# A change to a kernel

A Trainium2 kernel in raw Bass. Each change is traced through the code before it is run; then its result is given, and at the end why.

## The inputs

The reference program's inputs, by name, type and shape:

~~~text
x: float32 [8, 128, 128]
ctx_1024: float32 [8, 77, 128]
mask_1x1xSxS2_bk1: bool [1, 1, 128, 77]
L0_attn_ln_gamma: float32 [128]
L0_attn_ln_beta: float32 [128]
L0_attn_w_qkv: float32 [128, 384]
L0_attn_b_qkv: float32 [384]
L0_attn_w_out: float32 [128, 128]
L0_attn_b_out: float32 [128]
L0_xattn_Wq: float32 [128, 128]
L0_xattn_Wkv: float32 [128, 256]
L0_xattn_Wp: float32 [128, 128]
L0_xattn_bp: float32 [128]
L0_xattn_ln_g: float32 [8]
L0_xattn_ln_b: float32 [8]
L0_ffn_gate_w: float32 [8, 128]
L0_ffn_down_w: float32 [8, 64, 128]
L0_ffn_down_b: float32 [8, 64]
L0_ffn_up_w: float32 [8, 128, 64]
L0_ffn_up_b: float32 [8, 128]
L1_attn_ln_w: float32 [128]
L1_attn_ln_b: float32 [128]
L1_attn_r_w1: float32 [128, 64]
L1_attn_r_b1: float32 [64]
L1_attn_r_w2: float32 [64, 1]
L1_attn_r_b2: float32 [1]
L1_attn_Wq: float32 [128, 128]
L1_attn_bq: float32 [128]
L1_attn_Wk: float32 [128, 128]
L1_attn_bk: float32 [128]
L1_attn_Wv: float32 [128, 128]
L1_attn_bv: float32 [128]
L1_attn_Wo: float32 [128, 128]
L1_attn_bo: float32 [128]
L1_attn_in_w: float32 [128, 512]
L1_attn_conv_w: float32 [256, 4]
L1_attn_conv_b: float32 [256]
L1_attn_xproj_w: float32 [256, 40]
L1_attn_dt_w: float32 [8, 256]
L1_attn_dt_b: float32 [256]
L1_attn_A_log: float32 [256, 16]
L1_attn_Dp: float32 [256]
L1_attn_out_w: float32 [256, 128]
L1_xattn_W_q: float32 [128, 128]
L1_xattn_W_k: float32 [128, 128]
L1_xattn_W_v: float32 [128, 128]
L1_xattn_W_o: float32 [128, 128]
L1_ffn_gate_w: float32 [128, 8]
L1_ffn_Wg: float32 [8, 128, 256]
L1_ffn_Wu: float32 [8, 128, 256]
L1_ffn_Wd: float32 [8, 256, 128]
~~~

## The kernel

This version passes the check below. Parts that the changes do not touch are left out, as marked.

~~~python
from contextlib import ExitStack
import math
import numpy as np
import concourse.bass as bass
from concourse import mybir
F32 = mybir.dt.float32
BF16 = mybir.dt.bfloat16
U8 = mybir.dt.uint8
ALU = mybir.AluOpType
ACT = mybir.ActivationFunctionType
AX = mybir.AxisListType
B, T, D = 8, 128, 128
H, HD = 16, 8
G = 4
J = H // G
NU = B * G
NC = 77
VW = 32
HB = B // 2
E0, BN = 8, 64
KSEL = T // 4
TS = T - KSEL
DC, DS, DTR = 4, 16, 8
DIN = 2 * D
NH = DIN // 128
E1, IW = 8, 256
NI = IW // 128
EPS = 1e-5
MASKED = -1e30
K_PARTS = [(0, 32), (32, 64), (64, 96)] + [(n, n + 8) for n in range(96, B * H, 8)]
class Ring:
    def __init__(self, banks, full, copied, jobs):
        self.banks, self.full, self.copied, self.jobs = banks, full, copied, jobs
        self.index = {name: n for n, name in enumerate(jobs)}
        self.filled = self.emptied = 0
    def fill(self, pe, name):
        n, size = self.filled, len(self.banks)
        assert self.jobs[n] == name, (self.jobs[n], name)
        if n >= size:
            pe.wait_ge(self.copied, n - size + 1)
        self.filled += 1
        return self.banks[n % size]
    def take(self, reader, name):
        n = self.emptied
        assert self.jobs[n] == name, (self.jobs[n], name)
        reader.wait_ge(self.full, n + 1)
        self.emptied += 1
        return self.banks[n % len(self.banks)]
    def wait_copied(self, eng, *names):
        eng.wait_ge(self.copied, max(self.index[n] for n in names) + 1)
    def drain(self, pe):
        if self.filled:
            pe.wait_ge(self.copied, self.filled)
class Count:
    def __init__(self, sem):
        self.sem, self.n = sem, 0
    def then(self, ins):
        ins.then_inc(self.sem, 1)
        self.n += 1
        return self.n
class Attention:
    def __init__(self, sem, name, nk, scale, kM, V, Wo, XB, Xout, masked=False):
        self.nk, self.scale, self.kM, self.V = nk, scale, kM, V
        self.Wo, self.XB, self.Xout, self.masked = Wo, XB, Xout, masked
# ... lines 65 to 86 left out
ACT_JOBS = (["ctxT.0", "ctxT.1", "x0T.0", "x0T.1", "q1.0", "k1.0", "q1.1", "k1.1"]
# ... lines 88 to 93 left out
DVE_JOBS = (["kv.0", "kv.1", "kv.2", "kv.3", "v1.0", "v1.1", "q2.0", "q2.1"]
            + ["x2T.1", "logits8", "cT", "cexp", "up.0", "up.1", "scol"]
            + ["cumU", "va", "BC.0", "BC.1", "dposA.0", "dposA.1", "dposS.0", "dposS.1", "dl.0", "dl.1", "x5T.1", "logits6"])
def build(nc, a, out):
    ctx = ExitStack()
    with ctx:
        _build(nc, ctx, a, out)
def _build(nc, ctx, a, out):
    def sb(name, shape, dt=F32):
        return ctx.enter_context(nc.sbuf_tensor(name, shape, dt))
    def sem(name):
        return ctx.enter_context(nc.semaphore(name))
    PS = ctx.enter_context(nc.psum_tensor("PS", [128, 8, 512], F32))
    ident = sb("ident", [128, 128])
    identb = sb("identb", [128, 128], BF16)
    before = sb("before", [128, 128])
    after = sb("after", [128, 128])
# ... lines 111 to 114 left out
    part_pick = sb("part_pick", [96, 32], BF16)
    spread8 = sb("spread8", [E0, E0 * BN])
    xprojBC = sb("xprojBC", [128, NH, 3 * 2 * DS])
    earlier = sb("earlier", [8, 8, 8])
# ... lines 119 to 141 left out
    rw1 = sb("rw1", [128, D // 2]); rb1 = sb("rb1", [D // 2, 1]); rw2 = sb("rw2", [D // 2, 1]); rb2 = sb("rb2", [128, 1])
    Wqkvo4 = sb("Wqkvo4", [128, 4, D]); bqk4 = sb("bqk4", [128, 2]); bv4 = sb("bv4", [128, D])
    posbias = sb("posbias", [128, D])
    inw4 = sb("inw4", [128, 2 * DIN]); convw = sb("convw", [128, DIN, DC]); convb = sb("convb", [128, NH])
    convin = sb("convin", [128, DC, DIN])
    xprojT = sb("xprojT", [DTR, NH, 128])
    Wdt = sb("Wdt", [128, NH, DIN])
    xproj = sb("xproj", [128, NH, DTR + 2 * DS]); dtw = sb("dtw", [DTR, DIN]); dtb = sb("dtb", [128, NH])
    Alog = sb("Alog", [128, NH, DS]); Aneg = sb("Aneg", [128, NH, DS]); Dp = sb("Dp", [128, NH])
    outw4 = sb("outw4", [128, NH, D]); diagD = sb("diagD", [128, NH, 128])
    gate6 = sb("gate6", [128, E1])
    X = [sb(f"X{i}", [128, B, D]) for i in range(2)]
    XH = sb("XH", [128, B, D])
    XB = sb("XB", [128, B, D])
    xT = sb("xT", [128, B, T])
    ctxT = sb("ctxT", [128, B, NC])
    qT = sb("qT", [128, B, T])
    qG = sb("qG", [128, 2, G, T])
    big = sb("big", [128, J * B * T + B * H * VW])
# ... lines 161 to 171 left out
    R = sb("R", [128, B, D]); st = sb("st", [128, B, 6]); mv = sb("mv", [128, B, 2]); ve = sb("ve", [128, B]); rstd = sb("rstd", [128, B])
# ... lines 173 to 177 left out
    aring = Ring([0, 1, 2, 3], sem("act_bank_full"), sem("act_bank_copied"), ACT_JOBS)
# ... lines 179 to 182 left out
    def event(name):
        if name not in ev:
            ev[name] = sem(name)
        return ev[name]
# ... lines 187 to 189 left out
    def bank4(i, p=128):
        return PS[0:p, i, :].rearrange("p (b t) -> p b t", b=4)
    x_src = a["x"].rearrange("b t d -> t b d")
    def col(ap):
        return ap.rearrange("(p o) -> p o", o=1)
    def row(ap, p=128):
        return ap.rearrange("(o n) -> o n", o=1).to_broadcast([p, ap.shape[0]])
# ... lines 197 to 233 left out
    def loaded(eng, *keys):
        for k in keys:
            eng.wait_ge(ld[k], need[k])
    def load(eng, *keys):
        for k in keys:
            for dst, src in loads[k]:
                eng.dma_start(dst, src, allow_slow_non_contiguous=True).then_inc(ld[k], 16)
    W768 = B * TS
    du = untransposed[:].rearrange("p (h n) -> p h n", h=NH)
    xc = V2full[:, 0:NH * W768].rearrange("p (h n) -> p h n", h=NH)
    zs = V2full[:, NH * W768:2 * NH * W768].rearrange("p (h n) -> p h n", h=NH)
    delta = big[:, 0:2 * W768].rearrange("p (h n) -> p h n", h=NH)
    def spare(t):
        return t[:].rearrange("p b d -> p (b d)")[:, 0:W768]
    dA = [big[:, (2 + i) * W768:(3 + i) * W768] for i in range(2)] + [spare(X[0])]
    dBu = [big[:, (4 + i) * W768:(5 + i) * W768] for i in range(2)] + [spare(xT)]
    hst = [big[:, (6 + i) * W768:(7 + i) * W768] for i in range(2)] + [spare(sq)]
    hC = [big[:, (8 + i) * W768:(9 + i) * W768] for i in range(2)] + [spare(XB), spare(ctxN)]
    NDA, NDB, NHS, NHC = len(dA), len(dBu), len(hst), len(hC)
    kM2flat = kM2[:].rearrange("p j b n -> p (j b n)")
    Bsb = [kM2flat[:, i * W768:(i + 1) * W768] for i in range(2)]
    Csb = [kM2flat[:, 2 * W768:3 * W768], spare(XH)]
    sp_abs = big[:, 2 * W768:4 * W768].rearrange("p (h n) -> p h n", h=NH)
    sp_exp = big[:, 4 * W768:6 * W768].rearrange("p (h n) -> p h n", h=NH)
    sp_log = big[:, 6 * W768:8 * W768].rearrange("p (h n) -> p h n", h=NH)
    sp_relu = big[:, 8 * W768:10 * W768].rearrange("p (h n) -> p h n", h=NH)
    PADT = DC - 1 + T
    xpT = sb("xpT", [128, B, PADT])
    hrT = big[0:D // 2, 2 * B * T:3 * B * T].rearrange("p (b t) -> p b t", b=B)
    Srow = big[:, 0:B * T].rearrange("p (b t) -> p b t", b=B)
# ... lines 264 to 276 left out
    BC, BC3 = Ebflat[:, 0:W768], Ebflat[:, W768:].bitcast(BF16)[:, 0:W768]
# ... lines 278 to 305 left out
    def _(pool):
        P_ = nc.gpsimd
        def step(ins):
            pool.wait_ge(pool_step.sem, pool_step.then(ins))
        def affine(t, op, pattern, multiplier=1):
            return P_.affine_select(out=t, in_=t, compare_op=op, fill=1.0, base=0, pattern=pattern,
                                    channel_multiplier=multiplier)
# ... lines 313 to 316 left out
        step(P_.memset(eps_col[:], EPS))
        affine(ident[:], ALU.not_equal, [[-1, 128]]).then_inc(const_ready, 1)
        pool.wait_ge(const_ready, 1)
        P_.memset(identb[:], 0.0)
        P_.memset(before[:], 0.0)
# ... lines 322 to 329 left out
        def value_ones(*values):
            for v in values:
                ins = P_.memset(v[:, :, :, HD:VW], 0.0)
            step(ins)
            for v in values:
                ins = P_.memset(v[:, :, :, HD:HD + 1], 1.0)
            ins.then_inc(event("v_ones"), 1)
        powers = Count(ln_rstd)
        def rstds():
            for c in range(2):
                pool.wait_ge(ln_var, powers.n + 1)
                h = slice(c * HB, (c + 1) * HB)
                powers.then(P_.tensor_tensor(out=rstd[:, h], in0=ve[:, h], in1=neg_half[:], op=ALU.pow))
        def attention_pool(at, query_jobs, meanwhile={}, later=None):
            def queries(b):
                aring.wait_copied(pool, query_jobs[b // HB])
                if b >= 2:
                    pool.wait_ge(at.scores_ready, G * (b - 1))
                P_.tensor_tensor(out=qG[:, b % 2], in0=qT[:, b, :].rearrange("p (o t) -> p o t", o=1).to_broadcast([128, G, T]),
                                 in1=groupmask[:].rearrange("p (g o) -> p g o", o=1).to_broadcast([128, G, T]), op=ALU.mult)\
                    .then_inc(at.queries_ready, 1)
# ... lines 351 to 355 left out
            for b in range(B):
                pool.wait_ge(at.eps_ready, b + 1)
                P_.tensor_tensor(out=rstd[:, b:b + 1], in0=ve[:, b:b + 1], in1=neg_half[:, 0:1], op=ALU.pow)\
                    .then_inc(at.rstd_ready, 1)
# ... lines 360 to 363 left out
        def wide(bias):
            return bias[:].rearrange("p (o n) -> p o n", o=1).to_broadcast([128, B, D])
# ... lines 366 to 370 left out
        P_.tensor_tensor(out=spread8[:].rearrange("p (e c) -> p e c", e=E0), in0=spread8[:].rearrange("p (e c) -> p e c", e=E0),
                         in1=ident[0:E0, 0:E0].rearrange("p (e o) -> p e o", o=1).to_broadcast([E0, E0, BN]), op=ALU.mult)
# ... lines 373 to 376 left out
        def key_squares():
            dring.wait_copied(pool, "kv.3")
            P_.tensor_tensor(out=sq[0:NC], in0=qc[0:NC], in1=qc[0:NC], op=ALU.mult).then_inc(event("k_sq"), 1)
        k_parts = iter(K_PARTS)
        def key_rstds():
            if (part := next(k_parts, None)) is None:
                return
            n = slice(*part)
            pool.wait_ge(event("k_ss"), 2)
            P_.tensor_tensor(out=hr1[0:NC, n], in0=hvar[0:NC, n], in1=half_bh[0:NC, 0:n.stop - n.start], op=ALU.pow)\
                .then_inc(event("k_rstd"), 1)
        def residual1():
            loaded(pool, "x0", "x1", "a1")
            step(P_.tensor_tensor(out=XB[:], in0=X[0][:], in1=X[0][:], op=ALU.add))
            P_.tensor_tensor(out=XB[:], in0=XB[:], in1=wide(bo1), op=ALU.add).then_inc(at1.xb_ready, 1)
        def residual2():
            loaded(pool, "l2")
            P_.tensor_tensor(out=XB[:], in0=X[1][:], in1=wide(bp2), op=ALU.add).then_inc(at2.xb_ready, 1)
        pool.wait_ge(event("groupmask"), 1)
        attention_pool(at1, ("q1.0", "q1.1"), {1: key_squares, 2: residual1, 3: key_rstds, 4: key_rstds, 5: key_rstds},
                       key_rstds)
        dring.wait_copied(pool, "q2.0")
        pool.wait_ge(aring.full, aring.index["k2.1"] + 1)
        P_.tensor_tensor(out=sq[:, 0:HB], in0=qc[:, 0:HB], in1=qc[:, 0:HB], op=ALU.mult).then_inc(event("q_sq"), 1)
        pool.wait_ge(at1.x_ready, B)
        attention_pool(at2, ("q2T.0", "q2T.1"), {1: residual2})
        loaded(pool, "ssm")
        for j in range(DC):
            P_.tensor_tensor(out=convin[:, j, :], in0=inw4[:, 0:DIN], in1=convw[:, :, j], op=ALU.mult)
        for k in range(3):
            P_.tensor_copy(xprojBC[:, :, 2 * DS * k:2 * DS * (k + 1)], xproj[:, :, DTR:])
        for h in range(NH):
            ins = P_.tensor_scalar(out=diagD[:, h, :], in0=ident[:], scalar1=Dp[:, h:h + 1], scalar2=None,
                                   op0=ALU.mult)
        ins.then_inc(event("ssm_weights"), 1)
        for c in range(2):
            h = slice(c * HB, (c + 1) * HB)
            pool.wait_ge(event("ve4_ready"), c + 1)
            P_.tensor_tensor(out=rstd4[:, h], in0=ve4[:, h], in1=neg_half[:], op=ALU.pow).then_inc(event("rstd4_ready"), 1)
        for c in range(2):
            h = slice(c * HB, (c + 1) * HB)
            P_.tensor_tensor(out=rstd[:, h], in0=ve[:, h], in1=neg_half[:], op=ALU.pow).then_inc(event("rstd3_ready"), 1)
        pool.wait_ge(event("equal_scores"), 1)
        P_.tensor_tensor(out=eq, in0=eq, in1=before[:].rearrange("p (o t) -> p o t", o=1).to_broadcast([128, B, T]),
                         op=ALU.mult).then_inc(event("equal_earlier"), 1)
        value_ones(V5[:])
        aring.wait_copied(pool, "qa")
        P_.tensor_tensor(out=qGa, in0=qTa.rearrange("p (o b) k -> p o b k", o=1).to_broadcast([128, G, B, KSEL]),
                         in1=groupmask[:].rearrange("p (g o q) -> p g o q", o=1, q=1).to_broadcast([128, G, B, KSEL]),
                         op=ALU.mult).then_inc(event("qa_copies"), 1)
        for n in range(NH * DS - 1):
            s = n // NH
            pool.wait_ge(event("c_copied"), s + 1)
            pool.wait_ge(event("h_ready"), n + 1)
            if n >= NHC:
                pool.wait_ge(event("hC_used"), n - NHC + 1)
            P_.tensor_tensor(out=hC[n % NHC], in0=hst[n % NHS], in1=Csb[s % 2], op=ALU.mult)\
                .then_inc(event("hC_ready"), 1)
        rstds()
        attention_pool(at5, ("q5.0", "q5.1"))
        rstds()
    @block.scalar
    def _(act):
        A_ = nc.scalar.activation
        def step(ins):
            act.wait_ge(act_step.sem, act_step.then(ins))
        def copy_out(name, dst, view, func=ACT.Identity, **kw):
            A_(dst, view(aring.take(act, name)), func, **kw).then_inc(aring.copied, 1)
        def masked(name, dst, view, scale, shift):
            i = aring.take(act, name)
            for j in range(J):
                ins = A_(dst(j), view(i), ACT.Identity, scale=scale[:, j:j + 1],
                         **({"bias": shift[:, j:j + 1]} if shift is not None else {}))
            ins.then_inc(aring.copied, 1)
        def bank_full(i):
            return PS[:, i, :]
        def bank_ctx(i):
            return PS[:, i, 0:HB * NC].rearrange("p (b n) -> p b n", b=HB)
        def half(t, c):
            return t[:, c * HB:(c + 1) * HB, :]
        def attention_scalar(at, between):
            nk = at.nk
            for s in range(-1, NU + 16):
                if 1 <= s <= NU:
                    u = s - 1
                    act.wait_ge(at.probsT_ready, u + 1)
                    if u >= 3:
                        act.wait_ge(at.pv_done, u - 2)
                    A_(PT[0:nk, u % 3, :, :], bank4(3 + u % 2, nk), ACT.Copy).then_inc(at.probsT_copied, 1)
                if s + 1 < NU:
                    u = s + 1
                    act.wait_ge(at.shifted, u + 1)
                    A_(Eb[:, u % 3, :, 0:nk], Eb[:, u % 3, :, 0:nk], ACT.Exp, scale=at.scale).then_inc(at.exp_ready, 1)
                if s >= 6 and (s - 6) % G == 0 and (s - 6) // G < B:
                    b = (s - 6) // G
                    act.wait_ge(at.pv_done, G * b + G)
                    if b:
                        act.wait_ge(at.out_ready, b)
                    A_(outT[:], bank4(5 + b % 2), ACT.Copy).then_inc(at.outT_copied, 1)
                if s >= 12 and (s - 12) % G == 0 and (s - 12) // G < B:
                    b = (s - 12) // G
                    act.wait_ge(at.normedT_ready, b + 1)
                    if b >= 2:
                        act.wait_ge(at.proj_ready, b - 1)
                    A_(oNT[:, b % 2, :], PS[:, 7, 0:128], ACT.Copy).then_inc(at.normedT_copied, 1)
                if s in between:
                    between[s]()
        tables = iter(range(8))
        def table(func):
            k = next(tables)
            A_(table_out[:, k:k + 1], eps_col[:], func)
# ... lines 488 to 499 left out
        def x1_half():
            copy_out("x1T.0", half(xT, 0), bank4)
            copy_out("down3T", down3T[:], bank_full)
        def mixture_weights():
            copy_out("up3T", up3T[:], bank4)
            copy_out("gate3T", gate3T[:], lambda i: PS[:, i, 0:E0])
# ... lines 506 to 508 left out
        def key2_copies(c):
            masked(f"k2.{c}", lambda j: kM2[:, j, c * HB:(c + 1) * HB, :], bank_ctx, sc2, sh2)
        key2_copies(0)
        table(ACT.Sqrt)
        act.wait_ge(event("q_ss"), 1)
        A_(hr0[:], hss[:], ACT.Sqrt, scale=1.0 / HD, bias=eps_col[:]).then_inc(event("q_std"), 1)
        table(ACT.Exp)
        key2_copies(1)
# ... lines 517 to 519 left out
        dring.wait_copied(act, "logits8")
        A_(g8[:], g8[:], ACT.Exp).then_inc(event("gate3_exp"), 1)
        for c in range(2):
            for t in range(4):
# ... lines 524 to 547 left out
        W384 = HB * TS
        def conv_silu(h, c):
            copy_out(f"conv.{h}.{c}", xc[:, h, c * W384:(c + 1) * W384], lambda i: PS[:, i, 0:W384], ACT.Silu,
                     bias=convb[:, h:h + 1])
        conv_silu(0, 0)
        act.wait_ge(event("pa_shifted"), 1)
        A_(Pa, Pa, ACT.Exp, scale=1 / math.sqrt(HD)).then_inc(event("pa_exp"), 1)
        loaded(act, "ssm")
        A_(Aneg[:], Alog[:], ACT.Exp).then_inc(event("a_exp"), 1)
        conv_silu(0, 1)
        for c in range(2):
            conv_silu(1, c)
        for h in range(NH):
            for c in range(2):
                i = aring.take(act, f"delta.{h}.{c}")
                w = slice(c * W384, (c + 1) * W384)
                A_(sp_abs[:, h, w], PS[:, i, 0:W384], ACT.Abs, bias=dtb[:, h:h + 1])
                A_(sp_relu[:, h, w], PS[:, i, 0:W384], ACT.Relu, bias=dtb[:, h:h + 1]).then_inc(aring.copied, 1)
            act.wait_ge(aring.copied, aring.emptied)
            A_(sp_exp[:, h, :], sp_abs[:, h, :], ACT.Exp, scale=-1.0).then_inc(event("sp_exp"), 1)
        for h in range(NH):
            act.wait_ge(event("sp_exp"), h + 1)
            A_(sp_log[:, h, :], sp_exp[:, h, :], ACT.Ln, bias=1.0).then_inc(event("sp_log"), 1)
        table(ACT.Exp)
        for h in range(NH):
            for c in range(2):
                copy_out(f"z.{h}.{c}", zs[:, h, c * W384:(c + 1) * W384], lambda i: PS[:, i, 0:W384], ACT.Copy)
        def decay(n):
            s, h = n // NH, n % NH
            if n < NH:
                act.wait_ge(event("delta_ready"), n + 1)
            if n >= NDA:
                act.wait_ge(event("h_ready"), n - NDA + 1)
            A_(dA[n % NDA].rearrange("p (b t) -> p b t", b=B)[:, :, 1:TS],
               delta[:, h, :].rearrange("p (b t) -> p b t", b=B)[:, :, 1:TS],
               ACT.Exp, scale=Aneg[:, h, s:s + 1]).then_inc(event("dA_ready"), 1)
        def copy_spread(s, ready, copied, bank, dst):
            act.wait_ge(event(ready), s + 1)
            A_(dst[s % 2].rearrange("p (c n) -> p c n", c=2), PS[:, bank:bank + 2, 0:W384], ACT.Copy)\
                .then_inc(event(copied), 1)
        for s in range(DS):
            if s >= 2:
                act.wait_ge(event("dBu_ready"), NH * (s - 1))
            copy_spread(s, "b_ready", "b_copied", 4, Bsb)
            if s == 0:
                for h in range(NH):
                    decay(h)
            if s >= 2:
                act.wait_ge(event("hC_ready"), NH * (s - 1))
            copy_spread(s, "c_ready", "c_copied", 6, Csb)
            if s:
                for h in range(NH):
                    decay(NH * s + h)
        A_(zs[:], zs[:], ACT.Silu).then_inc(event("z_ready"), 1)
        for c in range(2):
            copy_out(f"x4T.{c}", half(xT, c), bank4)
        for c in range(2):
            copy_out(f"q5.{c}", half(qT, c), bank4)
        attention_scalar(at5, {NU + 5: lambda: copy_out("x5T.0", half(xT, 0), bank4)})
        for k in range(E1 * NI * 2):
            if k == NI * 2:
                dring.wait_copied(act, "logits6")
                A_(aff[:], aff[:], ACT.Exp).then_inc(event("aff_exp"), 1)
            act.wait_ge(event("gate_ready"), k + 1)
            if k >= 4:
                act.wait_ge(event("hidden_ready"), k - 3)
            A_(silu6[k % 4], PS[:, k % 2, :], ACT.Silu).then_inc(event("silu_ready"), 1)
    @block.vector
    def _(dve):
        V_ = nc.vector
        def step(ins):
            dve.wait_ge(dve_step.sem, dve_step.then(ins))
        def take(name):
            return dring.take(dve, name)
        def bank_full(i, p=128, n=512):
            return PS[0:p, i, 0:n]
        def half(t, c):
            return t[:, c * HB:(c + 1) * HB, :]
        var_sent = Count(ln_var)
        def norm_stats(src, c):
            for b in range(c * HB, (c + 1) * HB):
                ins = V_.bn_stats(st[:, b, :], src[:, b, :])
            step(ins)
            for b in range(c * HB, (c + 1) * HB):
                ins = V_.bn_aggr(mv[:, b, :], st[:, b, :])
            step(ins)
            var_sent.then(V_.tensor_scalar(ve[:, c * HB:(c + 1) * HB], mv[:, c * HB:(c + 1) * HB, 1], EPS, None, ALU.add))
        def norm_apply(src, dst, done, c):
            norm_apply.taken += 1
            dve.wait_ge(ln_rstd, norm_apply.taken)
            for b in range(c * HB, (c + 1) * HB):
                ins = V_.tensor_scalar(dst[:, b, :], src[:, b, :], mv[:, b, 0:1], rstd[:, b:b + 1],
                                       ALU.subtract, ALU.mult)
            ins.then_inc(event(done), 1)
        norm_apply.taken = 0
        def centre(W, k):
            w = W.rearrange("p (h d) -> p h d", h=H)
            step(V_.tensor_reduce(wmean[:, k, :], w, axis=AX.X, op=ALU.add))
            step(V_.tensor_scalar(wmean[:, k, :], wmean[:, k, :], 1.0 / HD, None, ALU.mult))
            return V_.tensor_tensor(w, w, wmean[:, k, :].rearrange("p (h o) -> p h o", o=1).to_broadcast([128, H, HD]),
                                    ALU.subtract)
        def head_sums(rows, squares, sums):
            dve.wait_ge(event(squares), 1)
            V_.tensor_reduce(hss[0:rows], sq[0:rows].rearrange("p b (h d) -> p (b h) d", d=HD), axis=AX.X,
                             op=ALU.add).then_inc(event(sums), 1)
            dve.wait_ge(event(sums), 1)
            V_.tensor_scalar(hvar[0:rows], hss[0:rows], 1.0 / HD, EPS, ALU.mult, ALU.add).then_inc(event(sums), 1)
            dve.wait_ge(event(sums), 2)
        def head_scale(rows, rstds, done):
            V_.tensor_tensor(sq[0:rows].rearrange("p b (h d) -> p (b h) d", d=HD),
                             qc[0:rows].rearrange("p b (h d) -> p (b h) d", d=HD),
                             rstds[0:rows].rearrange("p (n o) -> p n o", o=1).to_broadcast([rows, B * H, HD]),
                             ALU.mult).then_inc(event(done), 1)
        def attention_vector(at, between):
            nk = at.nk
            def scores(u):
                return PS[:, u % 3, 0:J * nk].rearrange("p (j k) -> p j k", j=J)
# ... lines 665 to 671 left out
                def row_of(lag):
                    b = (s - lag) // G
                    return b if s >= lag and (s - lag) % G == 0 and b < B else None
# ... lines 675 to 721 left out
        def wide(v, shape):
            return v.rearrange("p (b o) -> p b o", o=1).to_broadcast(shape)
# ... lines 724 to 748 left out
        def weights2():
            loaded(dve, "l2")
            centre(Wq2[:], 1).then_inc(event("w2_centred"), 1)
            step(V_.tensor_reduce(dmask[:], ident[:].rearrange("p (h d) -> p d h", d=HD), axis=AX.X, op=ALU.add))
            step(V_.tensor_tensor(gbpick[:], gbrow2[:], dmask[:].rearrange("p (o d) -> p o d", o=1).to_broadcast([128, 2, HD]),
                                  ALU.mult))
            step(V_.tensor_reduce(gb2[:], gbpick[:], axis=AX.X, op=ALU.add))
            V_.tensor_scalar(sc2[:], headmask[:], gb2[:, 0:1], None, ALU.mult)
            V_.tensor_scalar(sh2[:], headmask[:], gb2[:, 1:2], None, ALU.mult).then_inc(event("small2"), 1)
        def weights5():
            loaded(dve, "l5")
            V_.tensor_scalar(maskneg[:], mask8[:], MASKED, None, ALU.mult)
            step(V_.tensor_reduce(nmasked[:], mask8[:], axis=AX.X, op=ALU.add))
            step(V_.tensor_scalar(anykey[:], nmasked[:], float(NC), None, ALU.is_lt))
        def key_variances():
            head_sums(NC, "k_sq", "k_ss")
# ... lines 765 to 876 left out
        W384 = HB * TS
        for c in range(2):
            V_.tensor_copy(BC[:, c * W384:(c + 1) * W384], PS[0:96, take(f"BC.{c}"), 0:W384]).then_inc(dring.copied, 1)
        dve.wait_ge(dring.copied, dring.emptied)
        step(V_.tensor_copy(BCh, BC))
# ... lines 882 to 884 left out
        V_.tensor_copy(BC3[32:64], BCm[32:64])
        V_.tensor_tensor(BC3[64:96], BC[64:96], BCm[64:96], ALU.subtract).then_inc(event("bc_parts"), 1)
        dve.wait_ge(event("a_exp"), 1)
        V_.tensor_scalar(Aneg[:], Aneg[:], -1.0, None, ALU.mult)
# ... lines 889 to 906 left out
        for h in range(NH):
            dve.wait_ge(event("delta_ready"), h + 1)
            V_.tensor_tensor(du[:, h, :], delta[:, h, :], xc[:, h, :], ALU.mult).then_inc(event("du_ready"), 1)
        def scan(m):
            dve.wait_ge(event("dBu_ready"), m + 1)
            dve.wait_ge(event("dA_ready"), m + 1)
            if m >= NHS:
                dve.wait_ge(event("hC_ready"), m - NHS + 1)
            V_.tensor_tensor_scan(hst[m % NHS], dA[m % NDA], dBu[m % NDB], 0.0, ALU.mult, ALU.add)\
                .then_inc(event("h_ready"), 1)
        for n in range(NH * DS):
            s, h = n // NH, n % NH
            dve.wait_ge(event("b_copied"), s + 1)
            if n < NH:
                dve.wait_ge(event("du_ready"), n + 1)
            if n >= NDB:
                dve.wait_ge(event("h_ready"), n - NDB + 1)
            V_.tensor_tensor(dBu[n % NDB], du[:, h, :], Bsb[s % 2], ALU.mult).then_inc(event("dBu_ready"), 1)
            if n >= 1:
                scan(n - 1)
        scan(NH * DS - 1)
        n = NH * DS - 1
        dve.wait_ge(event("c_copied"), DS)
        dve.wait_ge(event("h_ready"), n + 1)
        dve.wait_ge(event("hC_used"), n - NHC + 1)
        V_.tensor_tensor(hC[n % NHC], hst[n % NHS], Csb[(DS - 1) % 2], ALU.mult).then_inc(event("last_hC_ready"), 1)
        V_.tensor_reduce(oaT.rearrange("p n (c q) -> p (n c) q", c=4), oa_heads.rearrange("p (b j) q -> p b q j", j=J),
                         axis=AX.X, op=ALU.add).then_inc(event("oaT_ready"), 1)
        dve.wait_ge(event("z_ready"), 1)
        for h in range(NH):
            dve.wait_ge(event("hC_used"), NH * (DS - 1) + h + 1)
            V_.tensor_tensor(xc[:, h, :].rearrange("p (c n) -> p c n", c=2), PS[:, 2 * h:2 * h + 2, 0:W384],
                             zs[:, h, :].rearrange("p (c n) -> p c n", c=2), ALU.mult).then_inc(event("y_gated"), 1)
        loaded(dve, "bc4")
        for c in range(2):
            V_.tensor_tensor(dpos[TS:T, c * HB:(c + 1) * HB, :],
                             PS[TS:T, take(f"dposA.{c}"), :].rearrange("p (b n) -> p b n", b=HB),
                             posbias[TS:T, :].rearrange("p (o n) -> p o n", o=1).to_broadcast([KSEL, HB, D]),
                             ALU.add).then_inc(dring.copied, 1)
        for c in range(2):
            V_.tensor_copy(dpos[0:TS, c * HB:(c + 1) * HB, :],
                           PS[0:TS, take(f"dposS.{c}"), :].rearrange("p (b n) -> p b n", b=HB)).then_inc(dring.copied, 1)
# ... lines 949 to 956 left out
        attention_vector(at5, {})
        V_.tensor_copy(half(xT, 1), bank4(take("x5T.1"))).then_inc(dring.copied, 1)
        dve.wait_ge(at5.x_ready, B)
        for e in range(E1 + 1):
# ... lines 961 to 997 left out
    def _(pe):
        M_ = nc.tensor.matmul
        def fill(ring, name):
            return ring.fill(pe, name)
        def half(t, c):
            return t[:, c * HB:(c + 1) * HB, :]
        def flat(ap):
            return ap.rearrange("p b t -> p (b t)")
        def transposes(name, srcs, rows, cols, ring=aring):
            i = fill(ring, name)
            for k, src in enumerate(srcs):
                ins = nc.tensor.transpose(PS[0:cols, i, k * rows:(k + 1) * rows], src, ident[0:rows, 0:rows])
            ins.then_inc(ring.full, 1)
        def product(ring, name, lhsT, rhs, rows=128, cols=512):
            i = fill(ring, name)
            M_(PS[0:rows, i, 0:cols], lhsT, rhs, start=True, stop=True).then_inc(ring.full, 1)
        def row_products(ring, name, lhsTs, rhs, rows=128, width=D):
            i = fill(ring, name)
            for k, lhsT in enumerate(lhsTs):
                ins = M_(PS[0:rows, i, k * width:(k + 1) * width], lhsT, rhs, start=True, stop=True)
            ins.then_inc(ring.full, 1)
        def transposed_half(stage, c, X_, ready, per_half, ring=aring):
            pe.wait_ge(ready, per_half * (c + 1))
            transposes(f"{stage}.{c}", [X_[:, b, :] for b in range(c * HB, (c + 1) * HB)], 128, 128, ring)
        def x_transposed(stage, X_, ready, per_half):
            for c in range(2):
                transposed_half(stage, c, X_, ready, per_half)
        def attention_tensor(at, between):
# ... lines 1026 to 1028 left out
            for s in range(-2, NU + 16):
# ... lines 1030 to 1042 left out
                def row_of(lag):
                    b = (s - lag) // G
                    return b if s >= lag and (s - lag) % G == 0 and b < B else None
# ... lines 1046 to 1050 left out
                if (b := row_of(11)) is not None:
                    pe.wait_ge(at.normed, b + 1)
                    if b:
                        pe.wait_ge(at.residual_ready, b)
                    nc.tensor.transpose(PS[:, 7, 0:128], oN[:, b % 2, :], ident[:]).then_inc(at.normedT_ready, 1)
                if (b := row_of(13)) is not None:
                    pe.wait_ge(at.normedT_copied, b + 1)
# ... lines 1058 to 1098 left out
        def x1_half():
            transposed_half("x1T", 0, X[1], at1.x_ready, HB)
            loaded(pe, "l3")
            transposes("down3T", [down3[:, k, :] for k in range(4)], 128, 128)
        def mixture_weights():
            transposes("up3T", [up3[:, 2 * k:2 * k + 2, :].rearrange("p e c -> p (e c)") for k in range(4)], 128, 128)
            transposes("gate3T", [gate3[:]], E0, 128)
# ... lines 1106 to 1118 left out
        def hidden(c, ts):
            if c:
                dring.wait_copied(pe, "x2T.1")
            else:
                aring.wait_copied(pe, "x2T.0")
            for t in ts:
                product(aring, f"hid.{t}.{c}", down3T[:, t * 128:(t + 1) * 128], half(xT, c))
# ... lines 1126 to 1132 left out
        i = fill(dring, "cT")
        nc.tensor.transpose(PS[0:8, i, 0:8], c8[:], ident[0:8, 0:8]).then_inc(dring.full, 1)
        dring.wait_copied(pe, "cT")
        i = fill(dring, "cexp")
# ... lines 1137 to 1189 left out
        W384 = HB * TS
# ... lines 1191 to 1198 left out
        for c in range(2):
            transposes(f"permT.{c}", [Perm[:, b, :] for b in range(c * HB, (c + 1) * HB)], 128, 128)
        def conv(h, c):
            i = fill(aring, f"conv.{h}.{c}")
            for j in range(DC):
                ins = M_(PS[:, i, 0:W384], convin[:, j, 128 * h:128 * h + 128],
                         xpT[:, c * HB:(c + 1) * HB, j:j + TS], start=(j == 0), stop=(j == DC - 1))
            ins.then_inc(aring.full, 1)
# ... lines 1207 to 1217 left out
        for c in range(2):
            conv(1, c)
        aring.wait_copied(pe, "conv.1.1")
        pe.wait_ge(event("pa_shifted"), 1)
        for c in range(2):
# ... lines 1223 to 1240 left out
                    ins = M_(PS[32 * g:32 * g + 32, 4 + c, n * 128:(n + 1) * 128].rearrange("p (j q) -> p j q", j=J),
                             va[r, n, 32 * g:32 * g + 32], PaT[r, 8 * g + 4 * n:8 * g + 4 * n + 4, :], start=True, stop=True)
        ins.then_inc(event("oa_ready"), 1)
        for h in range(NH):
            for c in range(2):
                product(aring, f"z.{h}.{c}", inw4[:, DIN + 128 * h:DIN + 128 * h + 128],
                        xpT[:, c * HB:(c + 1) * HB, DC - 1:DC - 1 + TS], cols=W384)
        pe.wait_ge(event("oa_masked"), 1)
        pe.wait_ge(event("bc_parts"), 1)
        def y_start():
            aring.drain(pe)
            for h in range(NH):
                for c in range(2):
                    M_(PS[:, 2 * h + c, 0:W384], diagD[:, h, :], xc[:, h, c * W384:(c + 1) * W384], start=True, stop=False)
        def spread(s):
            for k, (copied, ready) in enumerate((("b_copied", "b_ready"), ("c_copied", "c_ready"))):
                if s:
                    pe.wait_ge(event(copied), s)
                for c in range(2):
                    ins = M_(PS[:, 4 + 2 * k + c, 0:W384], part_pick[:, DS * k + s:DS * k + s + 1].to_broadcast([96, 128]),
                             BC3[:, c * W384:(c + 1) * W384], start=True, stop=True)
                ins.then_inc(event(ready), 1)
        def accumulate(s):
            for h in range(NH):
                n = NH * s + h
                if n < NH * DS - 1:
                    pe.wait_ge(event("hC_ready"), n + 1)
                else:
                    pe.wait_ge(event("last_hC_ready"), 1)
                for c in range(2):
                    ins = M_(PS[:, 2 * h + c, 0:W384], ident[:], hC[n % NHC][:, c * W384:(c + 1) * W384], start=False,
                             stop=(s == DS - 1))
                ins.then_inc(event("hC_used"), 1)
        for s in range(DS):
            spread(s)
            if s == 0:
                y_start()
            if s >= 2:
                accumulate(s - 2)
        accumulate(DS - 2)
        accumulate(DS - 1)
        pe.wait_ge(event("b_copied"), DS)
        pe.wait_ge(event("c_copied"), DS)
        pe.wait_ge(event("oaT_ready"), 1)
        for c in range(2):
            i = fill(dring, f"dposA.{c}")
            for b4 in range(HB):
                ins = M_(PS[TS:T, i, b4 * D:(b4 + 1) * D], oaT[:, c, 32 * b4:32 * b4 + 32], Wqkvo4[:, 3, :],
                         start=True, stop=True)
            ins.then_inc(dring.full, 1)
        pe.wait_ge(event("y_gated"), NH)
        for c in range(2):
            i = fill(dring, f"dposS.{c}")
            for b4 in range(HB):
                b = c * HB + b4
                for h in range(NH):
                    ins = M_(PS[0:TS, i, b4 * D:(b4 + 1) * D], xc[:, h, b * TS:(b + 1) * TS], outw4[:, h, :],
                             start=(h == 0), stop=(h == NH - 1))
            ins.then_inc(dring.full, 1)
        for c in range(2):
# ... lines 1301 to 1310 left out
        def gate_up(e, c):
            for i in range(NI):
                n = e * NI * 2 + NI * c + i
                if n >= 2:
                    pe.wait_ge(event("silu_ready"), n - 1)
                M_(PS[:, n % 2, :], Wg6[:, e, i * 128:(i + 1) * 128], half(xT, c), start=True, stop=True)\
                    .then_inc(event("gate_ready"), 1)
                if n >= 2:
                    pe.wait_ge(event("hidden_ready"), n - 1)
                M_(PS[:, 2 + n % 2, :], Wu6[:, e, i * 128:(i + 1) * 128], half(xT, c), start=True, stop=True)\
                    .then_inc(event("up_ready"), 1)
        def first_expert():
            pe.wait_ge(experts_loaded, 3 * 16)
            aring.drain(pe)
            gate_up(0, 0)
# ... lines 1326 to 1332 left out
        def down(e):
            for c in range(2):
                if 2 * e + c >= 4:
                    pe.wait_ge(event("summed"), B * (e - 2) + HB * (c + 1))
                pe.wait_ge(event("hidden_ready"), NI * 2 * (e + 1))
                for b4 in range(HB):
                    b = c * HB + b4
                    for i in range(NI):
                        ins = M_(PS[:, 4 + (2 * e + c) % 4, b4 * D:(b4 + 1) * D], hidE[e % 2][:, i, b * T:(b + 1) * T],
                                 Wd6[:, NI * e + i, :], start=(i == 0), stop=(i == NI - 1))
                ins.then_inc(event("down_ready"), 1)
# ... lines 1344 to 1350 left out
_INS = [
# ... lines 1352 to 1360 left out
_SHAPE = (B, T, D)
def kernel(**inputs):
# ... lines 1363 to 1366 left out
    for name in _INS:
# ... lines 1368 to 1371 left out
        args[name] = nc.dram_tensor(f"in_{name}", x.shape, mybir.dt.from_np(x.dtype), kind="ExternalInput").ap()
    out = nc.dram_tensor("out_x", _SHAPE, F32, kind="ExternalOutput").ap()
# ... lines 1374 to 1376 left out
~~~

## The check

Each version is built for the chip and then run in the instruction-level simulator with its race detector on. The run must end, and the outputs must be finite and agree with the reference within bounds. A version can fail by a data race, a semaphore race, a deadlock, NaN or inf, wrong values, a read of memory that it has not written, or a refusal by the build. The simulator fills memory that was never written with NaN and refuses most reads of bytes that still belong to an earlier tile. The race detector takes semaphore waits and drains, with what follows from them, as order. Queue order serves between TensorE's matmuls and transposes, except in the row-tile case below; on another engine it does not order a compute instruction's write after an earlier compute instruction's read, whatever the distance. It also counts as data races, when nothing orders them, two engines on one PSUM bank and 32-partition quadrant, reads included; two matmuls from different row tiles of one tiling mode into one bank and quadrant; and two Pool instructions in which different Q7 cores both read or both write the same 16 partitions, the cores being counted from each operand's start partition. A wait on an engine's compute instruction covers its earlier compute instructions. Most reads of SBUF or PSUM bytes last written under another tensor's name are refused, padding included.

## Change 1, to the kernel above

~~~diff
--- before.py
+++ after.py
@@ -148,7 +148,7 @@
     Wdt = sb("Wdt", [128, NH, DIN])
     xproj = sb("xproj", [128, NH, DTR + 2 * DS]); dtw = sb("dtw", [DTR, DIN]); dtb = sb("dtb", [128, NH])
     Alog = sb("Alog", [128, NH, DS]); Aneg = sb("Aneg", [128, NH, DS]); Dp = sb("Dp", [128, NH])
-    outw4 = sb("outw4", [128, NH, D]); diagD = sb("diagD", [128, NH, 128])
+    outw4 = sb("outw4", [128, NH, D])
     gate6 = sb("gate6", [128, E1])
     X = [sb(f"X{i}", [128, B, D]) for i in range(2)]
     XH = sb("XH", [128, B, D])
@@ -246,12 +246,15 @@
     def spare(t):
         return t[:].rearrange("p b d -> p (b d)")[:, 0:W768]
     dA = [big[:, (2 + i) * W768:(3 + i) * W768] for i in range(2)] + [spare(X[0])]
-    dBu = [big[:, (4 + i) * W768:(5 + i) * W768] for i in range(2)] + [spare(xT)]
+    PSflat = PS[:].rearrange("p k n -> p (k n)")
+    ypieces = [(0, 0, 512), (0, 512, 768), (1, 0, 256), (1, 256, 768)]
+    SPREAD = 3
+    dBu = [PSflat[:, 5 * 512 + i * W768:5 * 512 + (i + 1) * W768] for i in range(2)]
     hst = [big[:, (6 + i) * W768:(7 + i) * W768] for i in range(2)] + [spare(sq)]
     hC = [big[:, (8 + i) * W768:(9 + i) * W768] for i in range(2)] + [spare(XB), spare(ctxN)]
     NDA, NDB, NHS, NHC = len(dA), len(dBu), len(hst), len(hC)
     kM2flat = kM2[:].rearrange("p j b n -> p (j b n)")
-    Bsb = [kM2flat[:, i * W768:(i + 1) * W768] for i in range(2)]
+    xD = kM2flat[:, 0:2 * W768]
     Csb = [kM2flat[:, 2 * W768:3 * W768], spare(XH)]
     sp_abs = big[:, 2 * W768:4 * W768].rearrange("p (h n) -> p h n", h=NH)
     sp_exp = big[:, 4 * W768:6 * W768].rearrange("p (h n) -> p h n", h=NH)
@@ -404,10 +407,7 @@
         for j in range(DC):
             P_.tensor_tensor(out=convin[:, j, :], in0=inw4[:, 0:DIN], in1=convw[:, :, j], op=ALU.mult)
         for k in range(3):
-            P_.tensor_copy(xprojBC[:, :, 2 * DS * k:2 * DS * (k + 1)], xproj[:, :, DTR:])
-        for h in range(NH):
-            ins = P_.tensor_scalar(out=diagD[:, h, :], in0=ident[:], scalar1=Dp[:, h:h + 1], scalar2=None,
-                                   op0=ALU.mult)
+            ins = P_.tensor_copy(xprojBC[:, :, 2 * DS * k:2 * DS * (k + 1)], xproj[:, :, DTR:])
         ins.then_inc(event("ssm_weights"), 1)
         for c in range(2):
             h = slice(c * HB, (c + 1) * HB)
@@ -424,6 +424,10 @@
         P_.tensor_tensor(out=qGa, in0=qTa.rearrange("p (o b) k -> p o b k", o=1).to_broadcast([128, G, B, KSEL]),
                          in1=groupmask[:].rearrange("p (g o q) -> p g o q", o=1, q=1).to_broadcast([128, G, B, KSEL]),
                          op=ALU.mult).then_inc(event("qa_copies"), 1)
+        aring.wait_copied(pool, "conv.1.1")
+        for h in range(NH):
+            P_.tensor_scalar(out=xD[:, h * W768:(h + 1) * W768], in0=xc[:, h, :], scalar1=Dp[:, h:h + 1], scalar2=None,
+                             op0=ALU.mult).then_inc(event("xD_ready"), 1)
         for n in range(NH * DS - 1):
             s = n // NH
             pool.wait_ge(event("c_copied"), s + 1)
@@ -581,23 +585,18 @@
             A_(dA[n % NDA].rearrange("p (b t) -> p b t", b=B)[:, :, 1:TS],
                delta[:, h, :].rearrange("p (b t) -> p b t", b=B)[:, :, 1:TS],
                ACT.Exp, scale=Aneg[:, h, s:s + 1]).then_inc(event("dA_ready"), 1)
-        def copy_spread(s, ready, copied, bank, dst):
-            act.wait_ge(event(ready), s + 1)
-            A_(dst[s % 2].rearrange("p (c n) -> p c n", c=2), PS[:, bank:bank + 2, 0:W384], ACT.Copy)\
-                .then_inc(event(copied), 1)
+        for h in range(NH):
+            decay(h)
         for s in range(DS):
-            if s >= 2:
-                act.wait_ge(event("dBu_ready"), NH * (s - 1))
-            copy_spread(s, "b_ready", "b_copied", 4, Bsb)
-            if s == 0:
-                for h in range(NH):
-                    decay(h)
+            if s + 1 < DS:
+                decay(NH * (s + 1))
+            act.wait_ge(event("c_ready"), s + 1)
             if s >= 2:
                 act.wait_ge(event("hC_ready"), NH * (s - 1))
-            copy_spread(s, "c_ready", "c_copied", 6, Csb)
-            if s:
-                for h in range(NH):
-                    decay(NH * s + h)
+            A_(Csb[s % 2].rearrange("p (c n) -> p c n", c=2), PS[:, SPREAD:SPREAD + 2, 0:W384], ACT.Copy)\
+                .then_inc(event("c_copied"), 1)
+            if s + 1 < DS:
+                decay(NH * (s + 1) + 1)
         A_(zs[:], zs[:], ACT.Silu).then_inc(event("z_ready"), 1)
         for c in range(2):
             copy_out(f"x4T.{c}", half(xT, c), bank4)
@@ -914,17 +913,19 @@
                 dve.wait_ge(event("hC_ready"), m - NHS + 1)
             V_.tensor_tensor_scan(hst[m % NHS], dA[m % NDA], dBu[m % NDB], 0.0, ALU.mult, ALU.add)\
                 .then_inc(event("h_ready"), 1)
-        for n in range(NH * DS):
-            s, h = n // NH, n % NH
-            dve.wait_ge(event("b_copied"), s + 1)
-            if n < NH:
-                dve.wait_ge(event("du_ready"), n + 1)
-            if n >= NDB:
-                dve.wait_ge(event("h_ready"), n - NDB + 1)
-            V_.tensor_tensor(dBu[n % NDB], du[:, h, :], Bsb[s % 2], ALU.mult).then_inc(event("dBu_ready"), 1)
-            if n >= 1:
-                scan(n - 1)
-        scan(NH * DS - 1)
+        for s in range(DS):
+            dve.wait_ge(event("b_ready"), s + 1)
+            for h in range(NH):
+                n = NH * s + h
+                if s == 0:
+                    dve.wait_ge(event("du_ready"), h + 1)
+                if n >= NDB:
+                    dve.wait_ge(event("h_ready"), n - NDB + 1)
+                V_.tensor_tensor(dBu[n % NDB].rearrange("p (c n) -> p c n", c=2),
+                                 du[:, h, :].rearrange("p (c n) -> p c n", c=2),
+                                 PS[:, SPREAD:SPREAD + 2, 0:W384], ALU.mult).then_inc(event("dBu_ready"), 1)
+            for h in range(NH):
+                scan(NH * s + h)
         n = NH * DS - 1
         dve.wait_ge(event("c_copied"), DS)
         dve.wait_ge(event("h_ready"), n + 1)
@@ -935,8 +936,8 @@
         dve.wait_ge(event("z_ready"), 1)
         for h in range(NH):
             dve.wait_ge(event("hC_used"), NH * (DS - 1) + h + 1)
-            V_.tensor_tensor(xc[:, h, :].rearrange("p (c n) -> p c n", c=2), PS[:, 2 * h:2 * h + 2, 0:W384],
-                             zs[:, h, :].rearrange("p (c n) -> p c n", c=2), ALU.mult).then_inc(event("y_gated"), 1)
+            V_.tensor_tensor(xc[:, h, :], PSflat[:, h * W768:(h + 1) * W768], zs[:, h, :], ALU.mult)\
+                .then_inc(event("y_gated"), 1)
         loaded(dve, "bc4")
         for c in range(2):
             V_.tensor_tensor(dpos[TS:T, c * HB:(c + 1) * HB, :],
@@ -1247,40 +1248,49 @@
                         xpT[:, c * HB:(c + 1) * HB, DC - 1:DC - 1 + TS], cols=W384)
         pe.wait_ge(event("oa_masked"), 1)
         pe.wait_ge(event("bc_parts"), 1)
+        def y_piece(h, lo, hi):
+            return PSflat[:, h * W768 + lo:h * W768 + hi]
         def y_start():
-            aring.drain(pe)
-            for h in range(NH):
-                for c in range(2):
-                    M_(PS[:, 2 * h + c, 0:W384], diagD[:, h, :], xc[:, h, c * W384:(c + 1) * W384], start=True, stop=False)
-        def spread(s):
-            for k, (copied, ready) in enumerate((("b_copied", "b_ready"), ("c_copied", "c_ready"))):
-                if s:
-                    pe.wait_ge(event(copied), s)
-                for c in range(2):
-                    ins = M_(PS[:, 4 + 2 * k + c, 0:W384], part_pick[:, DS * k + s:DS * k + s + 1].to_broadcast([96, 128]),
-                             BC3[:, c * W384:(c + 1) * W384], start=True, stop=True)
-                ins.then_inc(event(ready), 1)
-        def accumulate(s):
-            for h in range(NH):
-                n = NH * s + h
-                if n < NH * DS - 1:
-                    pe.wait_ge(event("hC_ready"), n + 1)
-                else:
-                    pe.wait_ge(event("last_hC_ready"), 1)
-                for c in range(2):
-                    ins = M_(PS[:, 2 * h + c, 0:W384], ident[:], hC[n % NHC][:, c * W384:(c + 1) * W384], start=False,
-                             stop=(s == DS - 1))
-                ins.then_inc(event("hC_used"), 1)
+            pe.wait_ge(event("xD_ready"), NH)
+            for k in range(3):
+                M_(PS[:, k, :], ident[:], xD[:, k * 512:(k + 1) * 512], start=True, stop=False)
+        def spread_B(s):
+            if s:
+                pe.wait_ge(event("c_copied"), s)
+            spread(DS * 0 + s, "b_ready")
+        def spread_C(s):
+            pe.wait_ge(event("dBu_ready"), NH * (s + 1))
+            spread(DS * 1 + s, "c_ready")
+        def spread(r, ready):
+            for c in range(2):
+                ins = M_(PS[:, SPREAD + c, 0:W384], part_pick[:, r:r + 1].to_broadcast([96, 128]),
+                         BC3[:, c * W384:(c + 1) * W384], start=True, stop=True)
+            ins.then_inc(event(ready), 1)
+        def accumulate(s, h):
+            n = NH * s + h
+            if n < NH * DS - 1:
+                pe.wait_ge(event("hC_ready"), n + 1)
+            else:
+                pe.wait_ge(event("last_hC_ready"), 1)
+            for k, lo, hi in ypieces:
+                if k == h:
+                    ins = M_(y_piece(h, lo, hi), ident[:], hC[n % NHC][:, lo:hi], start=False,
+                             stop=(s == DS - 1 and (h, lo) != (0, 512)))
+            ins.then_inc(event("hC_used"), 1)
+        aring.drain(pe)
         for s in range(DS):
-            spread(s)
+            spread_B(s)
             if s == 0:
                 y_start()
-            if s >= 2:
-                accumulate(s - 2)
-        accumulate(DS - 2)
-        accumulate(DS - 1)
-        pe.wait_ge(event("b_copied"), DS)
+            else:
+                accumulate(s - 1, 0)
+            spread_C(s)
+            if s:
+                accumulate(s - 1, 1)
+        for h in range(NH):
+            accumulate(DS - 1, h)
         pe.wait_ge(event("c_copied"), DS)
+        pe.wait_ge(event("h_ready"), NH * DS)
         pe.wait_ge(event("oaT_ready"), 1)
         for c in range(2):
             i = fill(dring, f"dposA.{c}")
~~~

### Trace

1. Hunks in order.
 - `diagD` leaves SBUF.
 - `PSflat`, `ypieces`, `SPREAD = 3` appear. `dBu` becomes two PSUM slices and `xD` takes `kM2flat[:, 0:1536]` in place of `Bsb`.
 - Pool setup: the diagD products go, and `ssm_weights` rides on the last `tensor_copy`.
 - Pool: two `xD` products after `conv.1.1`, with `xD_ready`.
 - ACT: only C is copied, from banks 3 and 4. `decay` is reordered and `b_copied` goes.
 - DVE: `dBu` reads the B spread in PSUM; two products, then two scans per s.
 - DVE gate: reads `PSflat[:, h * W768:(h + 1) * W768]`.
 - PE: y sits in banks 0 to 2, B and C spreads share banks 3 and 4, and `accumulate(s, h)` goes by piece.

2. Geometry. W768 = 8*96 = 768. y for h=0 is columns 0..767: bank 0 and the first 256 columns of bank 1. y for h=1 is 768..1535: the last 256 columns of bank 1 and all of bank 2. `ypieces` cuts at 512, 768 and 1024, so no matmul crosses a bank. Spreads take 384 columns in each of banks 3 and 4. `dBu[0]` is 2560..3327 (bank 5 and half of 6), and `dBu[1]` is 3328..4095 (half of 6 and bank 7). The end is 4096, exactly the 8 banks.

3. Operand legality. Does any DVE instruction read two tensors from PSUM? The product reads `du` in SBUF and PS, and writes fp32 to PSUM. The scan reads `dA` in SBUF and `dBu` in PSUM. The gate reads PSflat and `zs`. Each has one PSUM input, which is what the Trainium skill's PSUM page allows. Pool touches only xc, Dp and kM2, all SBUF. Legal.

4. Removed block and `xD`. `ssm_weights` still counts 1 and its instruction follows the convin products. `xD` reads xc after `aring.wait_copied(pool, "conv.1.1")`, and conv.0.0 to conv.1.1 are ACT copies in that order, so all of xc is written. Dp was loaded under `loaded(pool, "ssm")`. kM2flat has 4*8*77 = 2464 columns; xD ends at 1536 where `Csb[0]` begins. PE waits `xD_ready` for 2. Views declared in the left-out lines 264 to 276 cannot be checked against kM2; the printed key reads of attention 2 are on PE ahead of conv. No printed conflict.

5. Could Pool's new wait block? ACT's conv copies need `pa_shifted`, which can need `qa_copies`, already issued by Pool before this wait. No printed conv step needs hC. Closed.

6. Spread handoff, s=0. `aring.drain(pe)` frees banks 0 to 3; `oa_masked` and `bc_parts` precede it. PE writes B and increments b_ready to 1. DVE makes dBu 0 and 1, so dBu_ready is 2. `spread_C(0)` waits for 2, then writes C. ACT waits c_ready 1, copies, c_copied is 1. `spread_B(1)` waits for 1. At s=7 the values are c_copied 7, dBu_ready 16, c_ready 8; at s=15 they are 15, 32, 16. Banks 3 and 4 thus pass PE, DVE, PE, ACT, PE with a semaphore at each handoff.

7. Does the ring of waits deadlock? Initially ACT runs decay 0 and 1, then decay 2, which has no h_ready wait as 2 < 3. C copy 0 follows, then decay 3 waits h_ready 1, from scan 0, whose dA_ready 1 exists. At s=7: decay 16 waits h_ready 14, the scans of s=6. PE's `accumulate(6, 0)` waits hC_ready 13, which needs c_copied 7 and h_ready 13, both before C copy 7. Pool's n=12 also waits hC_used 9, from `accumulate(4, 0)`, already issued. Scan 14 needs hC_ready 12. At s=15 no decay remains; C copy 15 waits hC_ready 28. The last DVE product waits hC_used 28, given by `accumulate(13, 1)`. No cycle.

8. Buffer reuse. dBu n waits h_ready n-1, so scan n-2 has read its slot. dA n waits h_ready n-2, so scan n-3 is done. hst m waits hC_ready m-2. Csb at s waits hC_ready 2(s-1), which covers the products of s-2. These close. Bank 6 is shared by the two dBu slots but only DVE touches it.

9. Accumulation bits. `y_start` issues three start=True matmuls, each covering a whole bank, so every column's bit is set; the two h share bank 1 without a second start. Values add correctly. The stop flag is skipped for (0, 512) so that bank 1 closes with h=1's piece. This shows that bank 1 belongs to both h until `accumulate(15, 1)`.

10. Does the gate respect that? DVE for h=0 executes `dve.wait_ge(event("hC_used"), NH * (DS - 1) + h + 1)`, which is 31, then reads `PSflat[:, 0:768]`, banks 0 and 1. hC_used reaches 31 at the end of `accumulate(15, 0)`. The next PE work is `accumulate(15, 1)`, waiting only for last_hC_ready 1, then writing `y_piece(1, 0, 256)`, columns 768..1023, which is bank 1 over all four quadrants.

11. Does another wait order the two? Between its last hC product and the gate, DVE has the `oaT` reduction and `z_ready`. z_ready is ACT's silu after its decays and copies, and does not depend on hC_used 32. In the other direction, PE waits on nothing from the gate until `y_gated`, after these matmuls. So a PE write and a DVE read of bank 1, in the same quadrants, are unordered. Before the change h=0 read banks 0 and 1 while h=1 was written to banks 2 and 3, so the wait for 31 sufficed. The Trainium skill's PSUM page says different columns of one bank and quadrant still collide. The gate for h=1 waits 32 and is safe.

12. Remaining place. dposA waits c_copied 16, h_ready 32 and oaT_ready, so the dBu reads in banks 5 to 7 are over before those banks are refilled; dposS waits y_gated 2. Closed as far as the printed lines go.

13. Weighing. Handoffs, slots and numbers hold, and no deadlock appears. The one fault is bank 1, where h=0's gate read has no order with the last h=1 accumulation; the missing order is structural and does not depend on timing. The forecast is a data race reported as a PSUM bank conflict between DVE and PE near the end of the scan section.

Verdict before the run: it fails with a data race (chance of passing: 4 in 100).

### Result

The version failed with a data race.

~~~text
PsumBankConflict: PSUM bank conflict (core 0): DVE READ(PS) and the earlier PE WRITE(PS) both use PSUM bank 1, partitions 0-31, and nothing orders them: the earlier instruction is PE instruction #1102 and engine DVE is only synchronized with PE instructions through #1101.
Prior Instruction I-4927 :  PE Matmult wait:S[last_hC_ready]>=1 out=[dt.float32@PS_set+768:[[4096, 128], [1, 256]]] in=[dt.float32@ctxN_set:[[1024, 128], [1, 256]], dt.float32@ident_set:[[128, 128], [1, 128]]] start_tensor_calc=False stop_tensor_calc=True tile_size=(128, 128) tile_position=(0, 0) 
Current Instruction I-2603 : DVE TensorTensor wait:S[hC_used]>=31 out=[dt.float32@V2_set:[[4096, 128], [1, 768]]] in=[dt.float32@PS_set:[[4096, 128], [1, 768]], dt.float32@V2_set+1536:[[4096, 128], [1, 768]]] op=AluOpType.mult  update:S[y_gated]++1
~~~

## Trying a fix

Steps 10 and 11 found this fault. PE #1102 (I-4927) writes PS+768, the first bank 1 piece of `accumulate(15, 1)`. DVE I-2603 reads columns 0 to 767 after `hC_used` 31, which covers PE only through #1101. The h=0 gate therefore needs count 32.

~~~diff
--- before.py
+++ after.py
@@ -936,5 +936,5 @@
         dve.wait_ge(event("z_ready"), 1)
         for h in range(NH):
-            dve.wait_ge(event("hC_used"), NH * (DS - 1) + h + 1)
+            dve.wait_ge(event("hC_used"), NH * DS)
             V_.tensor_tensor(xc[:, h, :], PSflat[:, h * W768:(h + 1) * W768], zs[:, h, :], ALU.mult)\
                 .then_inc(event("y_gated"), 1)
~~~

Count 32 comes from the last matmul of `accumulate(15, 1)`, so both gates follow every y write, and PE returns to those banks only after `y_gated`. PE needs `last_hC_ready`, which DVE issues before the gate, so the longer wait closes no cycle. The remaining risk is what the first error hid: how the simulator treats the missing stop flag on `(0, 512)`, and the later bank refills. Both look sound in the printed lines. Chance of passing: 88 in 100.

The patched version passed the check.

The run confirms the repair in the check; it was not run on a chip. The patch cures the fault: h=0's product reads bank 1, so it needs 32. It gives up the overlap of that product's bank 0 part with `accumulate(15, 1)`. "PE returns to those banks only after `y_gated`" rests on the left-out banks of `dring`, since `dposA` is filled before that wait; so does "Both look sound in the printed lines".

## Why change 1 failed

Two engines may not be unordered on one bank and quadrant, even at different columns. The check says so, and so does the Trainium skill's PSUM page. Before the change the same wait was enough, because h=0 had banks 0 and 1 to itself and h=1 had banks 2 and 3.

A chip can be harmed: that page measures PSUM_COLLISION and wrong reads when a TensorE write and a VectorE read overlap in time. Whether they would overlap here was not run.

The trace in hindsight. The trace's forecast was right, and steps 10 and 11 decided it.

Step 5 is false in "ACT's conv copies need `pa_shifted`": `conv_silu(0, 0)` stands before that wait, and only the other three follow it. Its "can need `qa_copies`" rests on left-out lines. So do step 4's loading of Dp and its use of kM2, and the `dring` banks in step 12. Step 4 is also false in "the printed key reads of attention 2": the PE lines that read those keys are left out.

The counts in steps 6 to 8 recompute correctly. The pass of the patched version supports the points held closed on deadlock, slots and the shared accumulation bank, in the simulator only.

To carry over. When PSUM accumulators are repacked so that two of them share a bank, recheck that each reader is ordered against every matmul into a bank and quadrant that it reads, not only against those into its own columns; if the reads are regrouped by bank, recount the semaphore they raise.
